# Attention stage: reordered vector-engine step for each block and an earlier write-out schedule for the last row groups

A Trainium2 kernel in raw Bass, reviewed for correctness before it was run.

## The reference

~~~python
import numpy as np
import jax
import jax.numpy as jnp
def _softmax(x, axis=-1):
    return jax.nn.softmax(x, axis=axis)
def _gelu(x):
    return jax.nn.gelu(x, approximate=True)
def _silu(x):
    return jax.nn.silu(x)
def _sigmoid(x):
    return jax.nn.sigmoid(x)
def _layernorm(x, axis=-1, eps=1e-05):
    m = jnp.mean(x, axis=axis, keepdims=True)
    v = jnp.var(x, axis=axis, keepdims=True)
    return (x - m) / jnp.sqrt(v + eps)
def _scatter_add(tgt, idx, src, axis=0):
    return tgt.at[idx].add(src)
def _segment_sum(src, seg, n):
    return jax.ops.segment_sum(src, seg, n)
kernel_name = 'mk_gnn_resnorm_d1_gnn_r8_e929a3'
def setup_inputs(seed: int=0):
    np.random.seed(seed)
    _w = jnp.asarray
    def _rec_inputs():
        import jax
        import jax.numpy as jnp
        _gk = jax.random.key(seed)
        x = -0.000202 + 1 * jax.random.normal(jax.random.fold_in(_gk, 1), (12500, 64), jnp.float32)
        _s = jax.random.randint(jax.random.fold_in(_gk, 2), (200000,), 0, 12500, jnp.int32)
        _d = jax.random.randint(jax.random.fold_in(_gk, 3), (200000,), 0, 12500, jnp.int32)
        _loop = jnp.arange(12500, dtype=jnp.int32)
        src = jnp.concatenate([_s, _d, _loop])
        dst = jnp.concatenate([_d, _s, _loop])
        _o = jnp.argsort(dst, stable=True)
        src = src[_o]
        dst = dst[_o]
        edge_attr_18 = 0.000175535 + 1.00015 * jax.random.normal(jax.random.fold_in(_gk, 11), (412500, 18), jnp.float32)
        return (x, src, dst, edge_attr_18)
    x, src, dst, edge_attr_18 = _rec_inputs()
    def _L0_gnn_setup():
        import jax, jax.numpy as jnp
        import numpy as np
        N = 12500
        E = 200000
        DIM = 64
        H = 4
        D = 8
        DH = D * H
        VD = DIM // H
        RPE_IN = 18
        key = jax.random.key(seed)
        ks = jax.random.split(key, 12)
        x = jax.random.normal(ks[0], (N, DIM), dtype=jnp.float32)
        edge_index = jax.random.randint(ks[1], (2, E), 0, N, dtype=jnp.int64)
        edge_attr = jax.random.normal(ks[2], (E, RPE_IN), dtype=jnp.float32)
        sc = lambda fan_in: 1.0 / np.sqrt(fan_in)
        qkv_w = jax.random.uniform(ks[3], (DIM, 2 * DH + DIM), jnp.float32, -sc(DIM), sc(DIM))
        qkv_b = jax.random.uniform(ks[4], (2 * DH + DIM,), jnp.float32, -sc(DIM), sc(DIM))
        k_rpe_w = jax.random.uniform(ks[5], (RPE_IN, DH), jnp.float32, -sc(RPE_IN), sc(RPE_IN))
        k_rpe_b = jax.random.uniform(ks[6], (DH,), jnp.float32, -sc(RPE_IN), sc(RPE_IN))
        q_rpe_w = jax.random.uniform(ks[7], (RPE_IN, DH), jnp.float32, -sc(RPE_IN), sc(RPE_IN))
        q_rpe_b = jax.random.uniform(ks[8], (DH,), jnp.float32, -sc(RPE_IN), sc(RPE_IN))
        v_rpe_w = jax.random.uniform(ks[9], (RPE_IN, DIM), jnp.float32, -sc(RPE_IN), sc(RPE_IN))
        v_rpe_b = jax.random.uniform(ks[10], (DIM,), jnp.float32, -sc(RPE_IN), sc(RPE_IN))
        return {'x': x, 'edge_index': edge_index, 'edge_attr': edge_attr, 'qkv_w': qkv_w, 'qkv_b': qkv_b, 'k_rpe_w': k_rpe_w, 'k_rpe_b': k_rpe_b, 'q_rpe_w': q_rpe_w, 'q_rpe_b': q_rpe_b, 'v_rpe_w': v_rpe_w, 'v_rpe_b': v_rpe_b}
    _L0_gnn_all = _L0_gnn_setup()
    _L0_gnn_in = {k: v for k, v in _L0_gnn_all.items() if k in ('qkv_w', 'qkv_b', 'k_rpe_w', 'k_rpe_b', 'q_rpe_w', 'q_rpe_b', 'v_rpe_w', 'v_rpe_b')}
    del _L0_gnn_all
    return {'x': x, 'src': src, 'dst': dst, 'edge_attr_18': edge_attr_18, 'L0_gnn_qkv_w': _L0_gnn_in['qkv_w'], 'L0_gnn_qkv_b': _L0_gnn_in['qkv_b'], 'L0_gnn_k_rpe_w': _L0_gnn_in['k_rpe_w'], 'L0_gnn_k_rpe_b': _L0_gnn_in['k_rpe_b'], 'L0_gnn_q_rpe_w': _L0_gnn_in['q_rpe_w'], 'L0_gnn_q_rpe_b': _L0_gnn_in['q_rpe_b'], 'L0_gnn_v_rpe_w': _L0_gnn_in['v_rpe_w'], 'L0_gnn_v_rpe_b': _L0_gnn_in['v_rpe_b']}
def reference(x, src, dst, edge_attr_18, L0_gnn_qkv_w, L0_gnn_qkv_b, L0_gnn_k_rpe_w, L0_gnn_k_rpe_b, L0_gnn_q_rpe_w, L0_gnn_q_rpe_b, L0_gnn_v_rpe_w, L0_gnn_v_rpe_b):
    import jax
    import jax.numpy as jnp
    def _L0_gnn_ref(x, edge_index, edge_attr, qkv_w, qkv_b, k_rpe_w, k_rpe_b, q_rpe_w, q_rpe_b, v_rpe_w, v_rpe_b):
        import jax, jax.numpy as jnp
        import numpy as np
        N = 12500
        E = 200000
        DIM = 64
        H = 4
        D = 8
        DH = D * H
        VD = DIM // H
        RPE_IN = 18
        n = x.shape[0]
        e = edge_index.shape[1]
        qkv = x @ qkv_w + qkv_b
        q = qkv[:, :DH].reshape(n, H, D)
        k = qkv[:, DH:2 * DH].reshape(n, H, D)
        v = qkv[:, 2 * DH:].reshape(n, H, VD)
        s = edge_index[0]
        t = edge_index[1]
        scale = jnp.float32(D) ** (-0.5)
        qe = q[s] * scale
        qe = qe + (edge_attr @ q_rpe_w + q_rpe_b).reshape(e, H, D)
        ke = k[t] + (edge_attr @ k_rpe_w + k_rpe_b).reshape(e, H, D)
        ve = v[t] + (edge_attr @ v_rpe_w + v_rpe_b).reshape(e, H, VD)
        compat = jnp.einsum('ehd,ehd->eh', qe, ke)
        m = jax.ops.segment_max(compat, s, num_segments=n)
        ex = jnp.exp(compat - m[s])
        den = jax.ops.segment_sum(ex, s, num_segments=n)
        attn = ex / (den[s] + 1e-16)
        msg = (ve * attn[..., None]).reshape(e, DIM)
        out = jax.ops.segment_sum(msg, s, num_segments=n)
        return out
    edge_index = jnp.stack([src, dst])
    x = _layernorm(x + _L0_gnn_ref(x, edge_index, edge_attr_18, L0_gnn_qkv_w, L0_gnn_qkv_b, L0_gnn_k_rpe_w, L0_gnn_k_rpe_b, L0_gnn_q_rpe_w, L0_gnn_q_rpe_b, L0_gnn_v_rpe_w, L0_gnn_v_rpe_b), axis=-1)
    return x
_drawn_inputs = setup_inputs
def setup_inputs(seed=0):
    import zlib
    import numpy as np
    out = dict(_drawn_inputs(seed))
    spreads = {}
    factors = {}
    for name, (base, spread) in spreads.items():
        noise = np.random.default_rng([zlib.crc32(name.encode()), seed]).standard_normal(out[name].shape)
        drawn = base * np.exp(spread * noise) if base else spread * noise
        out[name] = jnp.asarray(drawn.astype(out[name].dtype))
    for name, factor in factors.items():
        out[name] = (out[name] * factor).astype(out[name].dtype)
    return out
~~~

## The kernel before

This version passed the check below.

Parts that the change does not touch are left out, as marked.

~~~python
import itertools
import math
from contextlib import ExitStack
import numpy as np
import concourse.bass as bass
from concourse import mybir
F32 = mybir.dt.float32
BF16 = mybir.dt.bfloat16
I16 = mybir.dt.int16
I32 = mybir.dt.int32
ALU = mybir.AluOpType
ACT = mybir.ActivationFunctionType
AX = mybir.AxisListType
P = 128
N, E = 12500, 412500
DIM, H, D = 64, 4, 8
DH, VD = H * D, DIM // H
ATTR = 18
NB = math.ceil(N / P)
NN = NB * P
CT = 4
CE = CT * P
NU = 8
NS = 4
NCH = math.ceil(E / (CE * NU)) * NU
EP = NCH * CE
NT = NCH * CT
PU = 2
NP, PE, PT = NCH // PU, PU * CE, PU * CT
KV = DH + DIM
REC = KV + H
K0, V0 = H, H + DH
ROW = 104
WP = 101
WG = NCH // WP
WIN = 64
K_ROWS = WIN + ATTR + 1
FEAT = KV + DH
BIG = 2.0 ** 100
SUM = 4
RB = 4
QB = 8
YB = 42
SX = 128
XG = 7
# ... lines 46 to 61 left out
SLOTS = slots_by_rank(N, P, NB, E / N, 1e-3)
SMAX, SMIN = max(SLOTS), min(SLOTS)
RROWS = EP + P + CE
REAL_TILES = -(-E // P)
QX = DH + DIM + 1
NEAR = 7
COLS_4 = -(-NB // 4) * 4
LEAST = P - 2
ID = 2 ** 14
AHEAD = RB + 2
RANK_OF = [NB - 1, NB - 2, NB - 3, *range(NB - 3)]
NPS = NU // PU
# ... lines 74 to 76 left out
def gnn_kernel(nc, x, xT, src_lin, src_tiles, dst_lin, dst_tiles, attr, qkv_w, qkv_b, k_rpe_w, k_rpe_b,
               q_rpe_w, q_rpe_b, v_rpe_w, v_rpe_b, out):
    id_dram = nc.dram_tensor("id_dram", (NP, 3, PE), I16, kind="Internal").ap()
    kv_dram = nc.dram_tensor("kv_dram", (NN, KV), F32, kind="Internal").ap()
    rec_dram = nc.dram_tensor("rec_dram", (RROWS, ROW), F32, kind="Internal").ap()
    qx_dram = nc.dram_tensor("qx_dram", (NN, QX), F32, kind="Internal").ap()
    with ExitStack() as keep:
        def kept(name, shape, dt=F32):
            return keep.enter_context(nc.sbuf_tensor(name, shape, dt))
        T = dict(
# ... lines 87 to 108 left out
        T["qx_in"] = [keep.enter_context(nc.semaphore(f"qx_in{k}")) for k in range(QB)]
        T["rec_in_0"] = keep.enter_context(nc.semaphore("rec_in0"))
        digits = keep.enter_context(ExitStack())
        T["digits"] = digits.enter_context(nc.sbuf_tensor("digits", [P, 3, NT], F32))
# ... lines 113 to 118 left out
def tables_stage(nc, T, xT, src_lin, src_tiles, dst_lin, dst_tiles, qkv_w, qkv_b, k_rpe_w, k_rpe_b,
# ... lines 120 to 123 left out
    GT, NG = 64, 4
    GROUPS = -(-NT // GT)
    ROW_TILES = WG * CT
    COLS = ROW_TILES * NEAR
    LG = 16
    LGROUPS = COLS // LG
    NXG = NB // XG
    assert NT == WP * ROW_TILES and GT == 2 * ROW_TILES and COLS % LG == 0 and LG * P <= GT * P
    with ExitStack() as ctx:
        def sb(name, shape, dt=F32):
            return ctx.enter_context(nc.sbuf_tensor(name, shape, dt))
        def sem(name):
            return ctx.enter_context(nc.semaphore(name))
# ... lines 137 to 172 left out
        ps_count = ctx.enter_context(nc.psum_tensor("ps_count", [P, 512], F32))
        ps_hist = ctx.enter_context(nc.psum_tensor("ps_hist", [P, 512], F32))
        ps_row = ctx.enter_context(nc.psum_tensor("ps_row", [P, 512], F32))
        ps_x = [ctx.enter_context(nc.psum_tensor(f"ps_x{i}", [P, 8, P], F32)) for i in range(2)]
# ... lines 177 to 451 left out
def sort_stage(nc, T, x, attr, dst_tiles, id_dram, kv_dram, rec_dram, qx_dram):
# ... lines 453 to 456 left out
    with ExitStack() as ctx:
        def sb(name, shape, dt=F32):
            return ctx.enter_context(nc.sbuf_tensor(name, shape, dt))
        def sem(name):
            return ctx.enter_context(nc.semaphore(name))
# ... lines 462 to 474 left out
        more_dram = nc.dram_tensor("more_dram", (NB,), I32, kind="Internal").ap()
        PER_TURN = 4
        PASS_TURNS = COLS_4 // PER_TURN
# ... lines 478 to 507 left out
        def pb(name, shape):
            return ctx.enter_context(nc.psum_tensor(name, shape, F32))
        ps_const = ctx.enter_context(nc.psum_tensor("ps_const", [P, 8, P], BF16))
# ... lines 511 to 537 left out
        LOADS = {False: 16 * 3, True: 16 * 2}
        LOADED = {False: 0, True: 16 * 3 * (NCH // NU)}
        PARTS = 7
        PART = NB // PARTS
        sent = [sum(u * CT + m < REAL_TILES for u in range(c, NCH, NU) for m in range(CT)) for c in range(NU)]
        UNITS = {False: 0, True: NCH}
        RANKED = 10 + 3 + 5 + 4
        PAIRS = {False: 0, True: NP}
        HEAD = 2 * NU
        BOTH = 2 * COLS_4 + 2
        ONCE = COLS_4 + 2
# ... lines 549 to 589 left out
        def ends(u, n):
            return isinstance(u, int) and u >= NCH - n
        def slot(j, turn, back):
            return (j - back) % NU, turn + (j - back) // NU
# ... lines 594 to 601 left out
        def load_loop(sp, general):
# ... lines 603 to 605 left out
            def step(q, j, turn):
                if starts(q, NPS) and not general:
                    sp.wait_ge(slots_set[j], 2)
                else:
                    sp.wait_ge(ranked, z + PU * q - NU + PU)
                    sp.wait_ge(feats, z + PU * q - NU + PU)
# ... lines 612 to 614 left out
                sp.dma_start(ids_b[j][:, :, :], id_dram[at_q, :, :].partition_broadcast(P).rearrange("p a k e -> p (a k) e")).then_inc(loaded[j], 16)
                if not general:
                    w = sp.value_load(win_row[0:1, at_q], min_val=0, max_val=NN - WIN)
                    sp.dma_start(w_in[j][0:WIN, 0:KV], kv_dram[bass.ds(w, WIN), :]).then_inc(loaded[j], 16)
                    if starts(q, 2 * NPS) and q >= NPS:
                        for k in parts_at(q - NPS):
                            x_part_in(sp, k)
                    if isinstance(q, int) and q >= NP - NPS:
                        if q == NP - NPS:
                            sp.wait_ge(x_rows, 16 * PARTS)
# ... lines 625 to 628 left out
        def send_loop(pool, general):
# ... lines 630 to 636 left out
            def send(u, j):
# ... lines 638 to 640 left out
                for m in range(CT):
                    if not general and isinstance(u, int) and u * CT + m >= REAL_TILES:
                        continue
                    pool.indirect_dma_start(rec_dram[:, :], bass.IndirectOffsetOnAxis(place_i[j][:, m:m + 1], 0),
                                            recs[j][:, m, 0:ROW], None).then_inc(scattered[j], 16)
            def step(u, j, turn):
                if general:
                    if not starts(u, NS):
                        pool.wait_ge(feats, z + u - NS + 1)
                    gather(u, j, turn)
                if not starts(u, LAG):
                    send(u - LAG, slot(j, turn, LAG)[0])
            LAG = 4
# ... lines 654 to 656 left out
        def vector_loop(dve, general):
# ... lines 658 to 666 left out
            def ranks(u, j, turn):
                if general or not starts(u, 2):
                    dve.wait_ge(ranked, z + u - 1)
                jp, q = pair_of(j, turn)
# ... lines 671 to 690 left out
            def place(u, j):
# ... lines 692 to 695 left out
                dve.tensor_tensor(qk[j % NS][:, :, :], recs[j][:, :, REC:REC + DH], recs[j][:, :, K0:V0], ALU.mult).then_inc(dotted, 1)
            def total(u, j):
                dve.wait_ge(dotted, z + u + 1)
                dve.tensor_reduce(recs[j][:, :, 0:H], qk[j % NS][:, :, :].rearrange("p j (h d) -> p j h d", h=H),
# ... lines 700 to 707 left out
            def step(u, j, turn, column_of_order=None):
                at = lambda back: slot(j, turn, back)[0]
                if not ends(u, -2):
                    picks(u - 2, at(2))
                total(u - 3, at(3))
                if not ends(u, 2):
                    ranks(u + 2, *slot(j, turn, -2))
                if column_of_order:
                    column_of_order()
                if not ends(u, -2):
                    place(u - 2, at(2))
                if not ends(u, 2):
                    prepare(u + 2, at(-2))
            turn_of, chain = int(general), [0]
# ... lines 722 to 775 left out
            def head():
# ... lines 777 to 781 left out
                for u in range(HEAD - 4):
                    picks(u, at(u))
                    place(u, at(u))
                    total(u, at(u))
                    ranks(u + 1, at(u + 1), (u + 1) // NU)
                    prepare(u + 2, at(u + 2))
# ... lines 788 to 791 left out
                for v in (u + 2, u + 3):
                    ranks(v, at(v), v // NU)
                    prepare(v, at(v))
                total(u, at(u))
                picks(u + 1, at(u + 1))
                for v in (u + 4, u + 5):
# ... lines 798 to 807 left out
        def tensor_loop(pe, general):
# ... lines 809 to 822 left out
            def step(u, j, turn, column_of_order=None):
                jp, q = pair_of(j, turn)
                if j % PU == 0:
                    pe.wait_ge(hots_made, PAIRS[general] + q + 1)
                pe.wait_ge(table_ready, (NCH + 1 if general else 0) + u + 1)
                for m in range(CT):
                    last = nc.tensor.matmul(ps_cnt[:, 0:NB], lo_hot[jp][:, j % PU * CT + m, :], hi_hot[jp][:, j % PU * CT + m, :], start=False, stop=False,
                                            skip_group_check=True)
                last.then_inc(counted, 1)
                if j % PU == 0:
                    pe.wait_ge(lo_hotT_made, PAIRS[general] + q + 1)
                if not starts(u, 2):
                    pe.wait_ge(placed, z + u - 1)
                elif u == 1:
                    pe.wait_ge(more_steps, 4 if general else 1)
                for m in range(CT):
                    last = nc.tensor.matmul(ps_look[j % 2][:, m, 0:NB], lo_hotT[jp % 2][:, edges_of(j, m)], free_rec[j % 2][:, :],
# ... lines 840 to 845 left out
                elif j % PU == 0:
                    pe.wait_ge(dst_hotT_made, q + 1)
                if not starts(u, 2):
                    pe.wait_ge(kv_copied, z + u - 1)
                for m in range(CT):
                    tile = edges_of(j, m)
                    if general:
                        nc.tensor.matmul(ps_feat[j % 2][:, m, :], edge_in[jp][WIN:K_ROWS, tile], w_in[jp][WIN:K_ROWS, :],
                                         start=True, stop=False)
                        last = nc.tensor.matmul(ps_feat[j % 2][:, m, 0:KV], ident[:, :], kvg[j % NS][:, m, :], start=False, stop=True)
                    else:
                        last = nc.tensor.matmul(ps_feat[j % 2][:, m, :], edge_in[jp][0:K_ROWS, tile], w_in[jp][0:K_ROWS, :],
                                                start=True, stop=True)
# ... lines 859 to 864 left out
        def scalar_loop(act, general):
            z = UNITS[general]
            def records(u, j, turn):
                act.wait_ge(feats, z + u + 1)
                if general or not starts(u, NU):
                    act.wait_ge(scattered[j], (16 * sent[j] if general else 0) + 16 * CT * turn)
                act.activation(recs[j][:, :, K0:REC + DH], ps_feat[j % 2][:, :, :], ACT.Copy).then_inc(kv_copied, 1)
            def digits_to(u, j, turn):
                jp, q = pair_of(j, turn)
                if not starts(u, NU):
                    act.wait_ge(ranked, z + u - NU + PU)
                elif general:
                    act.wait_ge(ranked, z)
                act.activation(digit[jp][:, :, :], digits[:, :, bass.ds(q * PT, PT)], ACT.Copy).then_inc(digits_up, 1)
            def lo_offsets(u, j, turn):
                jp, q = pair_of(j, turn)
                act.wait_ge(loaded[jp], LOADED[general] + LOADS[general] * turn + LOADS[general])
                if not starts(u, 2 * PU):
                    act.wait_ge(looked, z + u - PU)
                elif general:
# ... lines 885 to 890 left out
            def dst_offsets(j):
                jp = j // PU
                if not general:
                    act.activation(edge_in[jp][0:WIN, :], ids_b[jp][0:WIN, 2, :], ACT.Abs, bias=minus_p[0:WIN, 0:1]).then_inc(dst_off, 1)
            def dst_turned(j, turn):
                jp, q = pair_of(j, turn)
                if not general:
                    act.wait_ge(dst_off, q + 1)
                    act.activation(edge_in[jp][0:WIN, :], edge_in[jp][0:WIN, :], ACT.Relu, scale=-1.0,
                                   bias=one[0:WIN, 0:1]).then_inc(dst_hotT_made, 1)
            def step(u, j, turn):
                ahead, ahead_turn = slot(j, turn, -2)
                soon = starts(u, 3)
                even = j % PU == 0
                more = not ends(u, 2)
                if even and not ends(u, 4):
                    digits_to(u + 4, *slot(j, turn, -4))
                if more and not soon:
                    if even:
                        lo_offsets(u + 2, ahead, ahead_turn)
                    else:
                        dst_offsets(ahead)
                act.wait_ge(counted, z + u + 1)
                act.activation(free_rec[(j + 1) % 2][:, :], ps_cnt[:, 0:NB], ACT.Copy).then_inc(table_ready, 1)
                if soon:
                    records(u, j, turn)
                    if even:
                        lo_offsets(u + 2, ahead, ahead_turn)
                    else:
                        dst_offsets(ahead)
                if more:
                    if even:
                        lo_turned(u + 2, ahead, ahead_turn)
                    else:
                        dst_turned(ahead, ahead_turn)
                if not starts(u, 4):
                    before, before_turn = slot(j, turn, 1)
                    records(u - 1, before, before_turn)
# ... lines 929 to 1054 left out
        def _(pool):
# ... lines 1056 to 1064 left out
            def gather_first(b):
                pool.indirect_dma_start(T["qx_ring"][b], None, qx_dram[:, :],
                                        bass.IndirectOffsetOnAxis(node_i[:, RANK_OF[b]:RANK_OF[b] + 1], 0)).then_inc(T["qx_in"][b], 16)
            for b in range(RB):
                gather_first(b)
            for j in range(NU):
# ... lines 1071 to 1114 left out
def attend_stage(nc, T, rec_dram, qx_dram, out):
    iota_row, iota_p, iota_f, ident, base, deg, more = (T[k] for k in ("iota_row", "iota_p", "iota_f", "ident", "base", "deg", "more"))
    ranked_deg, node_i, crowded = (T[k] for k in ("ranked", "node_i", "crowded"))
    with ExitStack() as ctx:
        def sb(name, shape, dt=F32):
            return ctx.enter_context(nc.sbuf_tensor(name, shape, dt))
        def sem(name):
            return ctx.enter_context(nc.semaphore(name))
        def pb(name, shape):
            return ctx.enter_context(nc.psum_tensor(name, shape, F32))
# ... lines 1125 to 1132 left out
        two_at = ends_of(2)
        rec_at = [0, *itertools.accumulate(most_of(r, RB) for r in range(1, RB))]
        rec_all = sb("rec_all", [P, max(rec_at[RB - 1], SX), ROW])
        qk_all = sb("qk_all", [P, max(two_at[2], SX), DH])
        msg_all = sb("msg_all", [P, max(two_at[2], SX), DIM])
        rec = [rec_0] + [rec_all[:, rec_at[r]:rec_at[r + 1], :] for r in range(RB - 1)]
        qk = [qk_all[:, two_at[i]:two_at[i + 1], :] for i in range(2)]
        msg = [msg_all[:, two_at[i]:two_at[i + 1], :] for i in range(2)]
        neg = [sb(f"neg{r}", [P, H]) for r in range(RB)]
        den = [sb(f"den{r}", [P, H]) for r in range(RB)]
        past = [sb(f"past{i}", [P, SMAX], BF16) for i in range(2)]
        prob_s = [sb(f"prob_s{i}", [P, H, max(on_pool)]) for i in range(2)]
# ... lines 1145 to 1161 left out
        rec_x, qk_x, msg_x = (t[:, 0:SX, :] for t in (rec_all, qk_all, msg_all))
        rec_c = sb("rec_c", [P, ROW])
        lg_x = sb("lg_x", [P, H, SX])
        past_x = sb("past_x", [P, SX])
        prob_x = sb("prob_x", [P, H, SX])
        neg_x, neg_c, fall, fall_e, den_x, den_c, log_c = (
            sb(k, [P, H]) for k in ("neg_x", "neg_c", "fall", "fall_e", "den_x", "den_c", "log_c"))
        acc_x = sb("acc_x", [P, DIM])
        acc_c = sb("acc_c", [P, DIM])
        ps_q = [pb(f"ps_q{i}", [P, 512]) for i in range(2)]
        ps_lg = [pb(f"ps_lg{i}", [P, H, P]) for i in range(2)]
        ps_prob = [pb(f"ps_prob{i}", [P, H, P]) for i in range(2)]
        ps_sum = [pb(f"ps_sum{i}", [P, 2 * SUM, DIM]) for i in range(2)]
        acc = [t[:, SUM, :] for t in ps_sum]
        ends, consts_set, opened, minus_set = (sem(n) for n in ("ends", "consts_set", "opened", "minus_set"))
        rec_in = [rec_in_0] + [sem(f"rec_in{r}") for r in range(1, RB)]
        y_out = [sem(f"y_out{k}") for k in range(3)]
        q_up, qk_made, dotted_all, past_made, with_known, topped, expd = (
            sem(n) for n in ("q_up", "qk_made", "dotted_all", "past_made", "with_known", "topped", "expd"))
        den_safe, den_inv, prob_copied, dve_spent, pool_spent, summed = (
            sem(n) for n in ("den_safe", "den_inv", "prob_copied", "dve_spent", "pool_spent", "summed"))
        whole, scaled, added, averaged, squared = (sem(n) for n in ("whole", "scaled", "added", "averaged", "squared"))
        rooted, inverted, grouped, normed = (sem(n) for n in ("rooted", "inverted", "grouped", "normed"))
        qx_x_in, xi_made, xr_in, x_maxed, x_expd, x_steps = (
            sem(n) for n in ("qx_x_in", "xi_made", "xr_in", "x_maxed", "x_expd", "x_steps"))
        x_sent = sem("x_sent")
        c_steps, c_whole, c_logged, c_made, c_out = (
            sem(n) for n in ("c_steps", "c_whole", "c_logged", "c_made", "c_out"))
        PASS, TILE, BEFORE = 17, 12, 7
        marks = [*range(0, NB - 28, 14), NB - 28, NB - 21, NB - 14, NB - 8, NB - 4, NB - 2, NB]
        groups = list(zip(marks, marks[1:]))
        group_of = {b: g for g, (b0, b1) in enumerate(groups) for b in range(b0, b1)}
        last_step = NB + 6
        def rows_of(b):
            return P if RANK_OF[b] < NB - 1 else N - (NB - 1) * P
        def y_part(b):
            return b // 14 % 3
        def y_turn(b):
            return 16 * 14 * (b // YB)
        def group_at(b):
            return next((g for g, (_, b1) in enumerate(groups) if b == b1 + 1), None)
        ready_at = {b: [] for b in range(-1, last_step)}
        ready = 0
        for b in range(last_step):
            for _ in range(1 if b < NB - 14 else 2 if b < NB else NB):
                if ready < NB and groups[group_of[ready]][1] + 3 <= b:
                    ready_at[b].append(ready)
                    ready += 1
        assert ready == NB
        def by_head(t):
            return t.rearrange("p (h d) -> p h d", h=H)
        def overflow(eng, loop, after=None, before=None):
            m = eng.value_load(crowded[0:1, 0:1], min_val=0, max_val=1)
            with eng.If(m > 0):
                if before:
                    before()
                passes = eng.alloc_register(f"passes_{loop.__name__}")
                eng.reg_mov(passes, 0)
                with eng.Fori(0, NB) as b:
                    loop(b, passes)
                if after:
                    after()
        def every_pass(eng, b, passes, one):
            m = eng.value_load(more[0:1, bass.ds(b, 1)], min_val=1, max_val=EP)
            with eng.Fori(0, m):
                one(eng.snap(passes))
                eng.reg_add(passes, passes, 1)
        block = ctx.enter_context(nc.Block(no_gpsimd_drain=True))
        @block.sync
        def _(sp):
            def sp_overflow(b, passes):
                sp.wait_ge(c_whole, b + 1)
                sp.dma_start(q_x[:, :], qx_dram[bass.ds(b * P, P), 0:DH]).then_inc(qx_x_in, 16)
            overflow(sp, sp_overflow)
        @block.gpsimd
        def _(pool):
            def pool_overflow(b, passes):
                def one(done):
                    pool.wait_ge(xi_made, done + 1)
                    pool.sem_inc(x_sent, 1)
                    pool.indirect_dma_start(rec_x[:, :, :].rearrange("p s f -> p (s f)"), None, rec_dram[:, :],
                                            bass.IndirectOffsetOnAxis(idx_x[:, 0:1], 0)).then_inc(xr_in, 16)
                every_pass(pool, b, passes, one)
                pool.wait_ge(c_made, b + 1)
                pool.sem_inc(x_sent, 1)
                pool.indirect_dma_start(rec_dram[:, :], bass.IndirectOffsetOnAxis(goal_i[:, 0:1], 0), rec_c[:, :],
                                        None).then_inc(c_out, 16)
                pool.wait_ge(c_out, 16 * b + 16)
            def pool_after():
                pool.indirect_dma_start(rec_0[:, 0:slots[0], :].rearrange("p s f -> p (s f)"), None, rec_dram[:, :],
                                        bass.IndirectOffsetOnAxis(qx[0][:, QX - 1:QX].bitcast(I32), 0)).then_inc(c_out, 16)
# ... lines 1253 to 1259 left out
            def gather_rec(b):
                if b < NB:
                    r = b % RB
                    pool.wait_ge(qx_in[b % QB], 16 * (b // QB) + 16)
                    if b >= RB:
                        pool.wait_ge(dve_spent, b - RB + 1)
                        pool.wait_ge(pool_spent, b - RB + 1)
                    pool.indirect_dma_start(rec[r][:, 0:slots[b], :].rearrange("p s f -> p (s f)"), None, rec_dram[:, :],
                                            bass.IndirectOffsetOnAxis(qx[b % QB][:, QX - 1:QX].bitcast(I32), 0)).then_inc(rec_in[r], 16)
            def send(b):
# ... lines 1270 to 1273 left out
            overflow(pool, pool_overflow, pool_after)
            for b in range(1, RB):
                gather_rec(b)
            for b in range(RB, AHEAD):
                gather_node(b)
            for b in range(last_step):
                if b < NB:
                    i, s, k = b % 2, slots[b], on_pool[b]
                    pool.wait_ge(prob_copied, b + 1)
                    if b >= 2:
                        pool.wait_ge(summed, b - 1)
                    products_of_values(pool, rec[b % RB], prob_s[i][:, :, 0:k], msg[i], s - k, s).then_inc(pool_spent, 1)
                for t in ready_at[b - 1]:
                    send(t)
                if b < NB:
                    gather_rec(b + RB)
                    gather_node(b + AHEAD)
            for k in range(3):
                pool.wait_ge(y_out[k], 16 * sum(y_part(b) == k for b in range(NB)))
        @block.tensor
        def _(pe):
            def edge(b):
                i, s = b % 2, slots[b]
                pe.wait_ge(past_made, b + 1)
                pe.wait_ge(rec_in[b % RB], 16 * (b // RB) + 16)
                pe.wait_ge(dotted_all, b + 1)
                nc.tensor.matmul(ps_lg[i][:, :, 1:s + 1], minus_ident[:, :], past[i][:, 0:s].unsqueeze(1).broadcast_to((P, H, s)),
                                 start=False, stop=False, skip_group_check=True)
                nc.tensor.matmul(ps_lg[i][:, :, 1:s + 1], ident[:, :], rec[b % RB][:, 0:s, 0:H].rearrange("p s h -> p h s"),
                                 start=False, stop=True, skip_group_check=True).then_inc(with_known, 1)
            for i in range(2):
# ... lines 1305 to 1308 left out
            for b in range(NB):
                i, s = b % 2, slots[b]
                if b + 1 < NB:
                    edge(b + 1)
                pe.wait_ge(dve_spent, b + 1)
                pe.wait_ge(pool_spent, b + 1)
                if b >= 2:
                    pe.wait_ge(whole, b - 1)
                for k in range(0, s, SUM):
                    n = min(SUM, s - k)
                    last = nc.tensor.matmul(ps_sum[i][:, 0:n, :], ident[:, :], msg[i][:, k:k + n, :], start=(k == 0),
                                            stop=(k + SUM >= s), skip_group_check=True)
                last.then_inc(summed, 1)
        @block.vector
        def _(dve):
            def chained(sem_of, kept):
# ... lines 1325 to 1328 left out
                return step
            end = chained(ends, [0, 0])
            def dve_overflow(b, passes):
                at_b = bass.ds(b, 1)
# ... lines 1333 to 1342 left out
                def one(done):
# ... lines 1344 to 1362 left out
                    x_step(dve.tensor_tensor(by_head(acc_c[:, :]), by_head(acc_c[:, :]),
                                             fall_e[:, :].unsqueeze(2).broadcast_to((P, H, VD)), ALU.mult))
                    x_step(products_of_values(dve, rec_x, prob_x[:, :, :], msg_x, 0, SX))
                    x_step(dve.tensor_reduce(acc_x[:, :], msg_x[:, :, :].rearrange("p s f -> p f s"), AX.X, ALU.add))
                    x_step(dve.tensor_tensor(acc_c[:, :], acc_c[:, :], acc_x[:, :], ALU.add))
# ... lines 1368 to 1386 left out
            for i in range(2):
                end(dve.memset(ps_lg[i][:, :, 0:1], -BIG / 2))
            def dot(b):
                i, s = b % 2, slots[b]
                dve.wait_ge(rec_in[b % RB], 16 * (b // RB) + 16)
                dve.wait_ge(q_up, b + 1)
                dve.tensor_tensor(qk[i][:, 0:s, :], rec[b % RB][:, 0:s, K0:V0], ps_q[i][:, 0:DH].unsqueeze(1).broadcast_to((P, s, DH)),
                                  ALU.mult).then_inc(qk_made, 1)
            def total(b):
                i, s = b % 2, slots[b]
                dve.wait_ge(qk_made, b + 1)
                dve.tensor_reduce(ps_lg[i][:, :, 1:s + 1].rearrange("p h s -> p s h"),
                                  qk[i][:, 0:s, :].rearrange("p s (h d) -> p s h d", h=H), AX.X, ALU.add).then_inc(dotted_all, 1)
            def top(b):
                i, s = b % 2, slots[b]
                dve.wait_ge(with_known, b + 1)
                dve.tensor_reduce(neg[b % RB][:, :], ps_lg[i][:, :, 0:s + 1], AX.X, ALU.max, negate=True).then_inc(topped, 1)
            def gather_sums(b):
                i = b % 2
                dve.wait_ge(summed, b + 1)
                dve.tensor_reduce(acc[i], ps_sum[i][:, 0:SUM, :].rearrange("p s f -> p f s"), AX.X, ALU.add).then_inc(whole, 1)
            def invert(b):
                dve.wait_ge(den_safe, b + 1)
                dve.reciprocal(den[b % RB][:, :], den[b % RB][:, :]).then_inc(den_inv, 1)
            def scale(b):
                i = b % 2
                dve.wait_ge(whole, b + 1)
                dve.wait_ge(den_inv, b + 1)
                dve.tensor_tensor(by_head(acc[i]), by_head(acc[i]),
                                  den[b % RB][:, :].unsqueeze(2).broadcast_to((P, H, VD)), ALU.mult).then_inc(scaled, 1)
            def residual(b):
                dve.wait_ge(scaled, b + 1)
                if b >= YB:
                    dve.wait_ge(y_out[y_part(b)], y_turn(b))
                dve.tensor_tensor(y[:, b % YB, :], acc[b % 2], qx[b % QB][:, DH:DH + DIM], ALU.add).then_inc(added, 1)
            def group(g, k):
                cols = slice(*groups[g])
                if k == 0:
                    dve.wait_ge(rooted, g + 1)
                    dve.reciprocal(rstd[:, cols], rstd[:, cols]).then_inc(inverted, 1)
                else:
                    dve.wait_ge(inverted, g + 1)
                    dve.tensor_tensor(shift[:, cols], minus_mean[:, cols], rstd[:, cols], ALU.mult).then_inc(grouped, 1)
            def dve_before():
                step = chained(c_steps, [0, 0])
                step(dve.tensor_scalar(left[:, :], deg[:, :], float(1 - SMIN), None, ALU.add))
                step(dve.tensor_scalar(next_x[:, :], base[:, :], float(SMIN - 1), float(EP), ALU.add, ALU.min))
                step(dve.tensor_single_scalar(wide[:, :], deg[:, :], float(SMIN), ALU.is_gt))
                step(dve.tensor_single_scalar(spare_row[:, :], iota_p[:, :], float(EP + SMAX + SX), ALU.add))
                step(dve.tensor_scalar(goal[:, :], next_x[:, :], spare_row[:, 0:1], None, ALU.subtract))
                step(dve.tensor_tensor(goal[:, :], goal[:, :], wide[:, :], ALU.mult))
                step(dve.tensor_scalar(goal[:, :], goal[:, :], spare_row[:, 0:1], None, ALU.add))
            def dve_after():
                dve.tensor_single_scalar(ranked_deg[:, :], ranked_deg[:, :], float(SMIN + 1), ALU.min).then_inc(c_steps, 1)
                dve.wait_ge(c_steps, BEFORE + TILE * NB + 1)
                dve.wait_ge(c_out, 16 * NB + 16)
            overflow(dve, dve_overflow, dve_after, dve_before)
            dve.tensor_scalar(cut[:, :], ranked_deg[:, :], -BIG, 2 * BIG, ALU.mult, ALU.add).then_inc(consts_set, 1)
            dot(0)
            total(0)
            top(0)
            for b in range(last_step):
                g = group_at(b - 1)
                if 2 <= b < NB + 2:
                    gather_sums(b - 2)
                if b + 1 < NB:
                    dot(b + 1)
                if 2 <= b < NB + 2:
                    scale(b - 2)
                if b < NB:
                    i, s, own = b % 2, slots[b], slots[b] - on_pool[b]
                    half = own // 2
                    dve.wait_ge(prob_copied, b + 1)
                    products_of_values(dve, rec[b % RB], ps_prob[i][:, :, 0:half], msg[i], 0, half)
                if 2 <= b < NB + 2:
                    residual(b - 2)
                if b + 1 < NB:
                    total(b + 1)
                if b < NB:
                    products_of_values(dve, rec[b % RB], ps_prob[i][:, :, half:own], msg[i], half, own).then_inc(dve_spent, 1)
                if g is not None:
                    group(g, 0)
                if b < NB:
                    invert(b)
                if g is not None:
                    group(g, 1)
                if b + 1 < NB:
                    top(b + 1)
        @block.scalar
        def _(act):
            def exps(p, logits, negated, totals):
                for h in range(H):
                    last = act.activation(p[:, h, :], logits[:, h, :], ACT.Exp, bias=negated[:, h:h + 1],
                                          accum_out=totals[:, h:h + 1])
                return last
            def act_overflow(b, passes):
                def one(done):
                    act.wait_ge(x_maxed, done + b + 1)
                    act.activation(fall_e[:, :], fall[:, :], ACT.Exp)
                    exps(prob_x, lg_x, neg_x, den_x).then_inc(x_expd, 1)
                every_pass(act, b, passes, one)
                act.wait_ge(x_maxed, act.snap(passes) + b + 1)
                act.activation(log_c[:, :], den_x[:, :], ACT.Ln).then_inc(c_logged, 1)
            def query(b):
                i = b % 2
                act.wait_ge(qx_in[b % QB], 16 * (b // QB) + 16)
                if b >= 2:
                    act.wait_ge(qk_made, b - 1)
                act.activation(ps_q[i][:, 0:DH], qx[b % QB][:, 0:DH], ACT.Copy).then_inc(q_up, 1)
            def mask(b):
                i, s = b % 2, slots[b]
                if b >= 2:
                    act.wait_ge(with_known, b - 1)
                act.activation(past[i][:, 0:s], iota_f[:, 0:s], ACT.Relu, scale=BIG, bias=cut[:, RANK_OF[b]:RANK_OF[b] + 1]).then_inc(past_made, 1)
            def softmax(b):
                i, s, k = b % 2, slots[b], on_pool[b]
                act.wait_ge(topped, b + 1)
                exps(ps_prob[i][:, :, 0:s], ps_lg[i][:, :, 1:s + 1], neg[b % RB], den[b % RB]).then_inc(expd, 1)
                act.wait_ge(expd, b + 1)
                if b >= 2:
                    act.wait_ge(pool_spent, b - 1)
                act.activation(prob_s[i][:, :, 0:k], ps_prob[i][:, :, s - k:s], ACT.Copy).then_inc(prob_copied, 1)
                act.activation(den[b % RB][:, :], den[b % RB][:, :], ACT.Identity, bias=tiny[:, 0:1]).then_inc(den_safe, 1)
            def statistics(b):
                row = y[:, b % YB, :]
                act.wait_ge(added, b + 1)
                act.activation(spread_out[:, 0, :], row, ACT.Copy, scale=-1.0 / DIM, accum_out=minus_mean[:, b:b + 1]).then_inc(averaged, 1)
                act.wait_ge(averaged, b + 1)
                act.activation(spread_out[:, 1, :], row, ACT.Square, bias=minus_mean[:, b:b + 1],
                               accum_out=spread[:, b:b + 1]).then_inc(squared, 1)
            def root(g):
                cols = slice(*groups[g])
                act.wait_ge(squared, groups[g][1])
                act.activation(rstd[:, cols], spread[:, cols], ACT.Sqrt, scale=1.0 / DIM, bias=eps[:, 0:1]).then_inc(rooted, 1)
                if groups[g][1] + 1 < NB - 1:
                    act.activation(warmed[:, :], tiny[:, 0:1], ACT.Exp)
            def normalise(b):
                row = y[:, b % YB, :]
                act.wait_ge(grouped, group_of[b] + 1)
                act.activation(row, row, ACT.Identity, scale=rstd[:, b:b + 1], bias=shift[:, b:b + 1]).then_inc(normed, 1)
            act.wait_ge(consts_set, 2)
# ... lines 1528 to 1534 left out
            for b in range(last_step):
# ... lines 1536 to 1544 left out
                if 2 <= b < NB + 2:
                    statistics(b - 2)
                if group_at(b) is not None:
                    root(group_at(b))
def products_of_values(eng, rec, prob, msg, s0, s1):
    return eng.tensor_tensor(
        msg[:, s0:s1, :].rearrange("p s (h d) -> p s h d", h=H),
        rec[:, s0:s1, V0:REC].rearrange("p s (h d) -> p s h d", h=H),
        prob.rearrange("p h s -> p s h").unsqueeze(3).broadcast_to((P, s1 - s0, H, VD)), ALU.mult)
def kernel(x, src, dst, edge_attr_18, L0_gnn_qkv_w, L0_gnn_qkv_b, L0_gnn_k_rpe_w, L0_gnn_k_rpe_b,
# ... lines 1555 to 1576 left out
    for name, a in arrays.items():
        a = np.ascontiguousarray(a)
        feed[f"in_{name}"] = a
        args.append(nc.dram_tensor(f"in_{name}", a.shape, mybir.dt.from_np(a.dtype), kind="ExternalInput").ap())
    args.append(nc.dram_tensor("out_y", (N, DIM), F32, kind="ExternalOutput").ap())
# ... lines 1582 to 1585 left out
~~~

## The change

The vector engine's per-block step is rearranged so that the next block's `dot` and `total` run first. The tensor engine can then start the next `edge` sooner. The two half products become one instruction, which saves a fixed cost per block, and `residual`, `invert` and the group statistics fill the gaps around it. For the last groups, rows are released for normalising and sending one step earlier, to shorten the tail.

~~~diff
--- before.py
+++ after.py
@@ -1203,9 +1203,10 @@
         ready_at = {b: [] for b in range(-1, last_step)}
         ready = 0
         for b in range(last_step):
             for _ in range(1 if b < NB - 14 else 2 if b < NB else NB):
-                if ready < NB and groups[group_of[ready]][1] + 3 <= b:
+                end = groups[group_of[ready]][1] if ready < NB else NB
+                if ready < NB and end + (3 if end < NB - 8 else 2) <= b:
                     ready_at[b].append(ready)
                     ready += 1
         assert ready == NB
         def by_head(t):
@@ -1446,33 +1447,30 @@
             total(0)
             top(0)
             for b in range(last_step):
                 g = group_at(b - 1)
+                if b + 1 < NB:
+                    dot(b + 1)
                 if 2 <= b < NB + 2:
                     gather_sums(b - 2)
                 if b + 1 < NB:
-                    dot(b + 1)
+                    total(b + 1)
                 if 2 <= b < NB + 2:
                     scale(b - 2)
                 if b < NB:
                     i, s, own = b % 2, slots[b], slots[b] - on_pool[b]
-                    half = own // 2
                     dve.wait_ge(prob_copied, b + 1)
-                    products_of_values(dve, rec[b % RB], ps_prob[i][:, :, 0:half], msg[i], 0, half)
+                    products_of_values(dve, rec[b % RB], ps_prob[i][:, :, 0:own], msg[i], 0, own).then_inc(dve_spent, 1)
                 if 2 <= b < NB + 2:
                     residual(b - 2)
-                if b + 1 < NB:
-                    total(b + 1)
-                if b < NB:
-                    products_of_values(dve, rec[b % RB], ps_prob[i][:, :, half:own], msg[i], half, own).then_inc(dve_spent, 1)
-                if g is not None:
-                    group(g, 0)
                 if b < NB:
                     invert(b)
                 if g is not None:
-                    group(g, 1)
+                    group(g, 0)
                 if b + 1 < NB:
                     top(b + 1)
+                if g is not None:
+                    group(g, 1)
         @block.scalar
         def _(act):
             def exps(p, logits, negated, totals):
                 for h in range(H):
~~~

## The check

The check is the build for the chip, then a run in the instruction-level simulator with its race detector on. The run must end, and the outputs must be finite and agree with the reference within bounds. The ways it can end:

A. it passes
B. a data race: two accesses to the same memory (SBUF, PSUM or DRAM) that nothing orders, a PSUM bank conflict among them
C. a semaphore race: a wait that different increments can meet, or an increment or clear that is not ordered with a wait and can change what the wait sees
D. deadlock or hang: instructions wait on each other for ever, whether the build finds the cycle, the simulator stops, or the run times out
E. NaN or inf turns up in an output or on the way
F. wrong values: finite, but they differ from the reference by more than the check allows
G. a read of memory that was never written or still holds another tile's data, or an access out of bounds
H. the build refuses the kernel: no space, an operand or instruction that the hardware rules do not allow, or a check of the builder such as low-precision accumulation
I. the chip stops the program with an error

## The review, before the run

**PSUM bank of `ps_sum` (highest risk).** `ps_sum[i]` is `[P, 2 * SUM, DIM]`, which is 8·64 = 512 fp32, exactly one bank. `acc = [t[:, SUM, :] for t in ps_sum]` sits in that same bank at columns 256–319. PE writes columns 0–255.

In step b, four accesses touch bank b%2: `gather_sums(b-2)`, `scale(b-2)`, `residual(b-2)`, and PE's summing matmuls for b. PE waits for `dve_spent >= b+1`, `pool_spent >= b+1` and `whole >= b-1`. It never waits on `added`.

- Before: `residual(b-2)` stood between the two half products, and only the second half incremented `dve_spent`. In-order completion on DVE therefore put the residual's PSUM read ahead of PE's write. The old code already relied on this rule, since its first half product carried no increment at all.
- After: the single product carries `.then_inc(dve_spent, 1)`, and `residual(b - 2)` follows it.

Take b = 2. Product(2) raises `dve_spent` to 3, and `whole` is already 1. Once Pool has raised `pool_spent` to 3, PE issues the `start=True` matmul into `ps_sum[0][:, 0:4, :]`. DVE meanwhile moves on to read `acc[0]` in the same bank on all 128 partitions. Pool's product waits on `prob_copied` and `summed`, neither of which follows this residual.

The same opening exists for every b from 2 to 97. The bytes are disjoint and `start` clears only bits, so the sums would probably survive. The Trainium skill's PSUM page, however, says that two engines on one bank and quadrant collide even at different columns, and that the pair must be guarded by bank. `scale(b-2)` is still before the increment and is safe.

**`qx` ring.** `gather_node(b + AHEAD)` with AHEAD = 6 and QB = 8 reuses the slot that `residual(b-2)` reads. If its unseen guard is `added`, it is safe. If it leans on `gather_rec`'s `dve_spent` wait, it is exposed by the same move.

**`ps_lg`.** `total(b+1)` now runs before the wait for `prob_copied >= b+1`. The previous step waited for `prob_copied >= b`, which follows softmax(b-1)'s `expd`. The last reader of that bank is therefore done. `edge(b-1)` is covered by `top(b-1)`.

**`qk`.** `dot(b+1)` overwrites the buffer that `total(b-1)` read. `top(b-1)` waited for `with_known`, which needed `dotted_all >= b`. Safe.

**`msg`.** Product(b) overwrites what PE's sum(b-2) read. `gather_sums(b-2)` waits `summed >= b-1` first. Safe.

**`ps_prob`, `den`, `neg`.** The product still waits for `prob_copied`, `invert` for `den_safe`, and `softmax(b+2)` for a `top` issued after product(b). Safe.

**Counts.** `dve_spent`, `qk_made`, `dotted_all`, `whole`, `scaled`, `added` and `den_inv` still rise once per block. `inverted` and `grouped` still rise once per group.

**Release schedule.** NB = 98 and last_step = 104. Group ends 90, 94, 96 and 98 now release at b = 92, 96, 98 and 100. All 98 rows become ready, so the assertion holds.

At b = 92, row 84 is normalised on ACT in the same step in which DVE runs its group. That DVE step needs softmax(92), and `top(93)` needs mask(93). If ACT issues `normalise` after `softmax(b)` and `mask(b+1)` is already out, there is no cycle. Those ACT lines are not shown. Pool sends `ready_at[b - 1]` only after waiting `prob_copied` for b, which suggests that `normalise` follows `softmax`. A small hang risk remains.

**`y` ring.** Reuse waits on `y_out` are unchanged, and sends only move earlier.

**Numerics and legality.** Merging the halves gives the same products over 0:own. The product and the residual each have one PSUM input. No new tile or uninitialised read appears.

The least trusted place is `residual(b - 2)` behind the `dve_spent` increment, against PE's next writes to the same `ps_sum` bank. The main doubt is whether the detector compares accesses by bank or by byte.

Chances: A 18%, B 67%, C 2%, D 9%, E 0.5%, F 1.5%, G 0.5%, H 1%, I 0.5%.

Forecast: B.

## The result

The version failed with a data race.

~~~text
PsumBankConflict: PSUM bank conflict (core 0): PE WRITE(ps_sum0) and the earlier DVE READ(ps_sum0) both use PSUM bank 6, partitions 0-31, and nothing orders them: the earlier instruction is DVE instruction #13659 and engine PE is only synchronized with DVE instructions through #13658. Two engines may not access one 2048-byte PSUM bank within the same 32-partition quadrant at the same time, reads included and whether or not their bytes overlap (here partitions 0-127 on DVE and 0-127 on PE): the bank is one single-ported RAM per partition and the hardware does not arbitrate. On trn2 the NEFF runs to completion and NRT reports TRAINIUM_NC_ERROR_TYPE_PSUM_COLLISION (NRT_EXEC_COMPLETED_WITH_ERR, code 1004), a colliding read can return corrupted data and a colliding Activation or DVE write is mostly dropped; measured for every pairing of a PE write, an Activation read or write and a DVE read or write in one block, clean across quadrants and across banks. Order the two with a semaphore wait, or put them on different banks. (neuron-cc's scheduler fences such pairs, in a pass concourse does not run; Tile serializes the accesses to each PSUM bank.)
Prior Instruction I-13593 : DVE TensorTensor wait:S[scaled]>=1 out=[dt.float32@y_set:[[2688, 128], [1, 64]]] in=[dt.float32@ps_sum0_set+256:[[512, 128], [1, 64]], dt.float32@qx_set+32:[[9506, 128], [1, 64]]] op=AluOpType.add  update:S[added]++1
Current Instruction I-11728 :  PE Matmult wait:S[whole]>=1 out=[dt.float32@ps_sum0_set:[[512, 128], [1, 256]]] in=[dt.float32@msg_all_set:[[8192, 128], [1, 256]], dt.float32@ident_set:[[128, 128], [1, 128]]] start_tensor_calc=True stop_tensor_calc=False tile_size=(128, 128) tile_position=(0, 0) 
~~~

## The repair

A later version passed the same check. Against the failing version:

~~~diff
--- before.py
+++ after.py
@@ -1442,33 +1442,32 @@
                 dve.wait_ge(c_steps, BEFORE + TILE * NB + 1)
                 dve.wait_ge(c_out, 16 * NB + 16)
             overflow(dve, dve_overflow, dve_after, dve_before)
             dve.tensor_scalar(cut[:, :], ranked_deg[:, :], -BIG, 2 * BIG, ALU.mult, ALU.add).then_inc(consts_set, 1)
             dot(0)
             total(0)
             top(0)
             for b in range(last_step):
                 g = group_at(b - 1)
+                if 2 <= b < NB + 2:
+                    gather_sums(b - 2)
                 if b + 1 < NB:
                     dot(b + 1)
                 if 2 <= b < NB + 2:
-                    gather_sums(b - 2)
+                    scale(b - 2)
                 if b + 1 < NB:
                     total(b + 1)
                 if 2 <= b < NB + 2:
-                    scale(b - 2)
+                    residual(b - 2)
                 if b < NB:
                     i, s, own = b % 2, slots[b], slots[b] - on_pool[b]
                     dve.wait_ge(prob_copied, b + 1)
                     products_of_values(dve, rec[b % RB], ps_prob[i][:, :, 0:own], msg[i], 0, own).then_inc(dve_spent, 1)
-                if 2 <= b < NB + 2:
-                    residual(b - 2)
-                if b < NB:
                     invert(b)
                 if g is not None:
                     group(g, 0)
                 if b + 1 < NB:
                     top(b + 1)
                 if g is not None:
                     group(g, 1)
         @block.scalar
         def _(act):
~~~

## Which parts matter

Each of these was run through the same check:

- only the part of the repair at lines 1451 to 1451 (from `if b + 1 < NB:`) of the failing version: failed with a data race ("RaceCondition: Single-core race (core 0) / WRITE(ps_sum0) without proper synchronization with prior op WRITE(ps_sum0) which is DVE instruction #13654, but this WRITE is only synchronized with DVE instructions through #13650. / Prior Instruction I-13581 : DVE TensorReduce wait:S[summed]>=1 out=[dt.float32@ps_sum0_set+256:[[512, 128], [1, 64]]] in=[dt.float32@ps_sum0_set:[[512, 128], [1, 64], [64, 4]]] op=AluOpType.add axis=AxisListType.X  update:S[whole]++1")
- only the part of the repair at lines 1454 to 1454 (from `gather_sums(b - 2)`) of the failing version: deadlocked ("DeadlockException: Deadlock detected! / simulate(): machine quiescent with 19 timeline(s) still parked — deadlock: /   core 0 I-10095: parked on SemWait { wait: SyncWait { sync_type: semaphore, id: 234, ant_name: Some("dve_spent"), wait_mode: sem_ge_imm, wait_value: Some(3), wait_reg: None }, receive_overhead_ns: 8 }")
- only the part of the repair at lines 1458 to 1458 (from `scale(b - 2)`) of the failing version: deadlocked ("DeadlockException: Deadlock detected! / simulate(): machine quiescent with 18 timeline(s) still parked — deadlock: /   core 0 I-10095: parked on SemWait { wait: SyncWait { sync_type: semaphore, id: 234, ant_name: Some("dve_spent"), wait_mode: sem_ge_imm, wait_value: Some(3), wait_reg: None }, receive_overhead_ns: 8 }")
- only the part of the repair at lines 1463 to 1465 (from `if 2 <= b < NB + 2:`) of the failing version: deadlocked ("DeadlockException: Deadlock detected! / simulate(): machine quiescent with 13 timeline(s) still parked — deadlock: /   core 0 I-10101: parked on SemWait { wait: SyncWait { sync_type: semaphore, id: 239, ant_name: Some("added"), wait_mode: sem_ge_imm, wait_value: Some(1), wait_reg: None }, receive_overhead_ns: 8 }")
- the repair without its part at lines 1451 to 1451 (from `if b + 1 < NB:`) of the failing version: deadlocked ("DeadlockException: Deadlock detected! / simulate(): machine quiescent with 19 timeline(s) still parked — deadlock: /   core 0 I-10095: parked on SemWait { wait: SyncWait { sync_type: semaphore, id: 234, ant_name: Some("dve_spent"), wait_mode: sem_ge_imm, wait_value: Some(3), wait_reg: None }, receive_overhead_ns: 8 }")
- the repair without its part at lines 1454 to 1454 (from `gather_sums(b - 2)`) of the failing version: failed with a data race ("RaceCondition: Single-core race (core 0) / WRITE(ps_sum0) without proper synchronization with prior op WRITE(ps_sum0) which is DVE instruction #13654, but this WRITE is only synchronized with DVE instructions through #13650. / Prior Instruction I-13581 : DVE TensorReduce wait:S[summed]>=1 out=[dt.float32@ps_sum0_set+256:[[512, 128], [1, 64]]] in=[dt.float32@ps_sum0_set:[[512, 128], [1, 64], [64, 4]]] op=AluOpType.add axis=AxisListType.X  update:S[whole]++1")

## Why

**Fault.** In step b of the vector loop the changed code runs the product that carries `.then_inc(dve_spent, 1)` and only afterwards `residual(b - 2)`. The residual reads `acc[b % 2]`, which is `ps_sum[i][:, SUM, :]`: columns 256–319 of the same 512-word bank whose columns 0–255 the tensor engine fills. Before its matmuls for block b, PE waits on `dve_spent >= b + 1`, `pool_spent >= b + 1` and `whole >= b - 1`. None of these follows the residual. Nor do the waits of `edge(b + 1)` ahead of them, since `total(b + 1)`, which raises `dotted_all`, now stands before the product. No wait of PE on `added` is printed.

**The message.**
- The PE instruction shows `wait:S[whole]>=1`. Since b - 1 = 1, this is block 2, writing `ps_sum0`.
- The DVE read shows `wait:S[scaled]>=1`, so it is `residual(0)`, issued in step 2.
- The residual directly follows product(2) in the code. If the residual is #13659, product(2) is #13658, which is exactly how far PE is synchronized.
- Step 2 runs dot(3), gather_sums(0), total(3), scale(0), product(2), residual(0). Counting back puts its start at #13654. The run with only part 1451 agrees: there `gather_sums(0)` comes first in step 2 and is #13654.

The columns are disjoint. The tool compares by bank and quadrant, "whether or not their bytes overlap".

The old order was safe because `residual(b - 2)` stood between the two half products, and only the second half raised `dve_spent`. While a block b+1 exists, `total(b + 1)` stood behind the residual too, and PE's `edge(b + 1)`, issued before the sums of block b, waits for its `dotted_all`.

**Repair.** It places gather_sums, scale and residual of block b-2 all before product(b). The `dve_spent` increment that PE already waits for now covers the residual's read. This is real ordering, so it cures the fault rather than hiding it.

**Runs of parts.** The repair moves three calls, so each part alone drops or duplicates a call. These runs fail for that reason.
- **1454 alone, or the repair without 1451:** no `gather_sums` is left. In step 2, `scale(0)` stands before product(2) and waits for `whole >= 1`, which nothing raises. Product(2) never runs and `dve_spent` stays at 2. PE's wait before its block 2 sums needs 3, and so does `gather_rec(6)` on Pool. The text does not say which of the two is I-10095.
- **1458 alone:** no `scale` is left. `residual(0)`, now placed before product(2), waits for `scaled >= 1` for ever, with the same result.
- **1463–1465 alone:** no `residual` is left. `statistics(0)` on the scalar engine waits for `added >= 1` for ever.
- **1451 alone, or the repair without 1454:** `gather_sums(0)` runs twice. The later write is not printed. In the second of these runs no `scale` precedes it, and PE's next write to `ps_sum0` lies behind the blocked residual. It is therefore most likely the second `gather_sums(0)`, unordered with the first.

**Not the fault.** The release schedule (`end + (3 if end < NB - 8 else 2)`), the merged product and the placing of the two `group` halves are unchanged in the repaired version, which passes.

**Not settled.** No run keeps all three calls once each and moves only the residual. By the code, putting `residual(b - 2)` right after `scale(b - 2)` should be enough, as should making PE wait for `added >= b - 1` (both not run). Whether moving `gather_sums` ahead of `dot` and `scale` ahead of `total` is needed for the check, or serves timing only, is not shown.

## On a chip

Yes, it can do harm when the two accesses overlap in time. The Trainium skill's PSUM page says hardware does not arbitrate a PE write against a VectorE read in one bank and quadrant, disjoint columns included: the run ends with status 1004 and the read can return wrong data, which here would enter `y`. How often the residual and the matmul would overlap in this kernel was not measured.

## The review in hindsight

The forecast was right, and so was the place. The deciding step was listing what PE waits for before it refills `ps_sum[b%2]` and noting "It never waits on `added`". The review then saw that `residual(b - 2)` had moved behind the only `dve_spent` increment. It worked the case at b = 2, the trip the tool reported, and chose bank rather than byte as the unit of conflict.

One remark is too mild: "the sums would probably survive". That looks only at PE's partial sums. The endangered value is the residual's read of `acc`, which the PSUM page says can come back wrong even from disjoint columns.

The stated hang risk from the earlier release schedule did not materialise: the repaired version keeps that schedule and passes.

## What to carry to other kernels

When instructions move around an increment, list every access that used to stand before it and ask which other engine relied on that increment to cover them. An increment on one instruction says nothing about the instruction issued after it. For PSUM, do this by 2 KiB bank and quadrant, reads included: a result parked in spare columns of an accumulation bank keeps the bank busy until its last reader is done.
